# A change to a kernel

A Trainium2 kernel in Tile for eight cores. Each change is traced through the code before it is run; then its result is given, and at the end why.

## The inputs

From the reference program:

~~~python
kernel_name = 'mk_metaformer_d1_conv_nhwc128_321da1'
~~~

The reference program's inputs, by name, type and shape, before any split over the cores:

~~~text
x: bfloat16 [16, 128, 128, 128]
L0_conv_wq: bfloat16 [128, 128]
L0_conv_bq: bfloat16 [128]
L0_conv_wk: bfloat16 [128, 128]
L0_conv_bk: bfloat16 [128]
L0_conv_wv: bfloat16 [128, 128]
L0_conv_bv: bfloat16 [128]
L0_conv_wo: bfloat16 [128, 128]
L0_conv_bo: bfloat16 [128]
L0_conv_gamma: bfloat16 [128]
L0_conv_beta: bfloat16 [128]
L0_ffn_gate_w: bfloat16 [64, 128]
L0_ffn_gate_b: bfloat16 [64]
L0_ffn_weight1: bfloat16 [64, 129, 512]
L0_ffn_weight2: bfloat16 [64, 513, 128]
~~~

## The kernel

This version passes the check below.

~~~python
import numpy as np
from concourse import mybir, bass
from concourse.libnrt import PhysicalAddress
import concourse.replica_groups as rg
ALL = ("core_a", "core_b", "hbm")
P = 128
H = 128
W = 128
E = 64
F32 = mybir.dt.float32
BF = mybir.dt.bfloat16
I32 = mybir.dt.int32
U32 = mybir.dt.uint32
AF = mybir.ActivationFunctionType
OP = mybir.AluOpType
NT = 16384
NG = 16
GH = 8
def input_shard_spec():
    return {
        "x": (ALL, None, None, None),
        "L0_ffn_weight1": (ALL, None, None),
        "L0_ffn_weight2": (ALL, None, None),
    }
def _route(arm, r):
    dst = arm.logical - arm.logical % 8 + r
    ph = rg.logical_to_physical_core_id(dst, node_id_4=arm.node_id_4, trn_type="TRN2")
    pa = PhysicalAddress.from_phys(ph, node_id=arm.node_id_4)
    return pa.pnc, pa.rid, rg.get_dma_mask_from_physical(arm.pa.phys, ph)
def _mask_of(arm, src):
    base = arm.logical - arm.logical % 8
    a = rg.logical_to_physical_core_id(base + src, node_id_4=arm.node_id_4, trn_type="TRN2")
    b = rg.logical_to_physical_core_id(base, node_id_4=arm.node_id_4, trn_type="TRN2")
    return bin(rg.get_dma_mask_from_physical(a, b)).count("1")
def kernel(tc, ins, outs):
    nc = tc.nc
    x, out = ins["x"], outs[0]
    pid = nc.partition_id()
    v, s, g, te, sy = nc.vector, nc.scalar, nc.gpsimd, nc.tensor, nc.sync
    iota_np = np.tile(np.arange(128, dtype=np.float32), (128, 1))
    ident_np = np.eye(128, dtype=np.float32)
    hb = np.arange(128) // 16
    mask_np = np.where(hb[:, None] == hb[None, :], 0.0, -1e30).astype(np.float32)
    off_np = np.zeros((128, 64), np.float32)
    for q in range(8):
        off_np[:64, q * 8:q * 8 + 8] = 16 * q
        off_np[64:, q * 8:q * 8 + 8] = 16 * q + 1
    const_np = np.concatenate([iota_np, ident_np, mask_np, off_np, np.triu(np.ones((128, 128), np.float32), 1)], axis=1)
    const_d = nc.inline_tensor(const_np)
    from contextlib import ExitStack
    with ExitStack() as es:
        cp = es.enter_context(tc.sbuf_pool(name="const", bufs=1))
        big = es.enter_context(tc.sbuf_pool(name="big", bufs=1))
        wk = es.enter_context(tc.sbuf_pool(name="work", bufs=2))
        w1p = es.enter_context(tc.sbuf_pool(name="work1", bufs=1))
        sqp = es.enter_context(tc.sbuf_pool(name="sqp", bufs=3))
        sm = es.enter_context(tc.sbuf_pool(name="small", bufs=2))
        dr = es.enter_context(tc.tile_pool(name="dram", bufs=1, space=bass.MemoryType.DRAM))
        pst = es.enter_context(tc.psum_pool(name="pst", bufs=2))
        psq = es.enter_context(tc.psum_pool(name="psq", bufs=2))
        psl = es.enter_context(tc.psum_pool(name="psl", bufs=1))
        psm = es.enter_context(tc.psum_pool(name="psm", bufs=2))
        X = [big.tile([P, H, W], BF, name=f"X{b}") for b in range(2)]
        xhp = es.enter_context(tc.sbuf_pool(name="xhp", bufs=2))
        XH = [xhp.tile([P, H, W], BF, name=f"XH{b}", tag="xh") for b in range(2)]
        tdram = dr.tile([2 * NT, W], BF, name="tdram")
        land = dr.tile([7, 8, P, 32 * W], BF, name="land")
        for c in range(8):
            sy.dma_start(out=X[0][:, 16 * c:16 * c + 16, :], in_=x[0, :, 16 * c:16 * c + 16, :])
        s.preload_act_table_set("natural_log_exp_and_others")
        cst = cp.tile([P, 576], F32, name="cst")
        s.dma_start(out=cst[:], in_=const_d[:, :])
        iota, identf, hmask, offt = cst[:, 0:128], cst[:, 128:256], cst[:, 256:384], cst[:, 384:448]
        ident = cp.tile([P, P], BF, name="ident")
        v.tensor_copy(ident[:], identf)
        wall = cp.tile([P, 4, P], BF, name="wall")
        for i, n in enumerate(("wq", "wk", "wv", "wo")):
            s.dma_start(out=wall[:, i, :], in_=ins["L0_conv_" + n][:, :])
        gwn = cp.tile([E, W], BF, name="gwn")
        s.dma_start(out=gwn[:], in_=ins["L0_ffn_gate_w"][:, :])
        qk_b = cp.tile([1, 2, P], BF, name="qkb")
        s.dma_start(out=qk_b[:, 0, :], in_=ins["L0_conv_bq"][:].unsqueeze(0))
        s.dma_start(out=qk_b[:, 1, :], in_=ins["L0_conv_bk"][:].unsqueeze(0))
        gb = cp.tile([P, 2, W], BF, name="gb")
        s.dma_start(out=gb[:, 0, :], in_=ins["L0_conv_gamma"][:].partition_broadcast(P))
        s.dma_start(out=gb[:, 1, :], in_=ins["L0_conv_beta"][:].partition_broadcast(P))
        for c in range(8):
            sy.dma_start(out=X[1][:, 16 * c:16 * c + 16, :], in_=x[1, :, 16 * c:16 * c + 16, :])
        b1n = cp.tile([8, 512], BF, name="b1n")
        b2n = cp.tile([8, P], BF, name="b2n")
        s.dma_start(out=b1n[:], in_=ins["L0_ffn_weight1"][:, 128, :])
        s.dma_start(out=b2n[:], in_=ins["L0_ffn_weight2"][:, 512, :])
        wT = cp.tile([P, 3, P], BF, name="wT")
        for j, i in enumerate((0, 1, 3)):
            pt = pst.tile([P, 1024], BF, name="pt")
            te.transpose(pt[:, :P], wall[:, i, :], ident[:])
            v.tensor_copy(wT[:, j, :], pt[:, :P])
        gwT = cp.tile([P, E], BF, name="gwT")
        gmn = cp.tile([E, 1], F32, name="gmn")
        v.tensor_reduce(gmn[:], gwn[:], mybir.AxisListType.X, OP.add)
        v.tensor_scalar(gmn[:], gmn[:], 1.0 / 128, None, OP.mult)
        gwc = cp.tile([E, W], BF, name="gwc")
        v.tensor_scalar(gwc[:], gwn[:], gmn[:], None, OP.subtract)
        pt = pst.tile([P, 1024], BF, name="pt")
        te.transpose(pt[:, :E], gwc[:], ident[:E, :E])
        v.tensor_copy(gwT[:], pt[:, :E])
        b1T = cp.tile([P, 8, 4], F32, name="b1T")
        b2T = cp.tile([P, 8], F32, name="b2T")
        pt = pst.tile([P, 1024], BF, name="pt")
        for j in range(4):
            te.transpose(pt[:, 8 * j:8 * j + 8], b1n[:].rearrange("e (p j) -> e j p", j=4)[:, j, :], ident[:8, :8])
        te.transpose(pt[:, 32:40], b2n[:], ident[:8, :8])
        v.tensor_copy(b1T[:].rearrange("p e j -> p j e"), pt[:, 0:32].rearrange("p (j e) -> p j e", j=4))
        v.tensor_copy(b2T[:], pt[:, 32:40])
        def stats(st, n, eps, tag, pp=P):
            d = sm.tile([pp, n], F32, name="d_" + tag)
            vv = sm.tile([pp, n], F32, name="v_" + tag)
            rs = sm.tile([pp, n], F32, name="r_" + tag)
            mn = sm.tile([pp, n], F32, name="m_" + tag)
            v.tensor_tensor(d[:], st[:, :, 1], st[:, :, 4], OP.subtract)
            v.tensor_tensor(vv[:], st[:, :, 2], st[:, :, 5], OP.add)
            v.scalar_tensor_tensor(d[:], d[:], 32.0, d[:], OP.mult, OP.mult)
            v.tensor_tensor(vv[:], vv[:], d[:], OP.add)
            s.activation(rs[:], vv[:], AF.Ln, bias=epsc[0:pp, eps:eps + 1], scale=1.0 / 128)
            s.activation(rs[:], rs[:], AF.Exp, scale=-0.5)
            v.tensor_tensor(mn[:], st[:, :, 1], st[:, :, 4], OP.add)
            v.scalar_tensor_tensor(mn[:], mn[:], -0.5, rs[:], OP.mult, OP.mult)
            return mn, rs
        a1o = [cp.tile([P, 8, 8], BF, name=f"a1o{b}") for b in range(2)]
        a2o = [cp.tile([P, 8, 8], BF, name=f"a2o{b}") for b in range(2)]
        pland = [cp.tile([P, 8, 520], BF, name=f"pland{b}") for b in range(2)]
        cand = []
        cc = es.enter_context(tc.collective(
            replica_groups=[list(range(8))],
            shared_outs=[land[:]] + [t[:] for t in a1o + a2o + pland], sems=14))
        def send_part(st):
            b, h0 = st // 4, (st % 4) * 32
            for arm in tc.SwitchCoreId([mybir.EngineType.Pool], n=128):
                r = arm.logical % 8
                if r == 0:
                    if st == 0:
                        cc.wait_entry_barrier(synchronizes=[land[:, 0]])
                    cc.wait_inc(cc.sems[st], sum(_mask_of(arm, k) for k in range(1, 8)), acquire=[land[:, st]])
                else:
                    pp, rid, m = _route(arm, 0)
                    cc.remote_dma(land[r - 1, st], X[b][:, h0:h0 + 32, :].rearrange("p h w -> p (h w)"),
                                  remote_sem=cc.sems[st], pid=pp, routing_id=rid, dma_engine_mask=m)
            with tc.If(pid == 0):
                qs = [sy.dma_start(out=out[b, :, h0:h0 + 32, :], in_=X[b][:, h0:h0 + 32, :])]
                for k in range(1, 8):
                    qs.append(sy.dma_start(out=out[2 * k + b, :, h0:h0 + 32, :].rearrange("c h w -> c (h w)"), in_=land[k - 1, st]))
                for n in range(2, 8):
                    tc.add_manual_dep(qs[n].ins, qs[n - 2].ins.name,
                                      mybir.DependencyInfo(mybir.DependencyClass.Sync, mybir.DependencyReason.DATA),
                                      reason="two stores in flight, so that other transfers of this core are not queued behind many")
        epsc = cp.tile([P, 2], F32, name="epsc")
        v.memset(epsc[:, 0:1], 1e-6)
        v.memset(epsc[:, 1:2], 1e-5)
        onec = cp.tile([P, 2], BF, name="onec")
        v.memset(onec[:, 0:1], 1.0)
        v.memset(onec[:, 1:2], 1.0 / 128)
        tri = cp.tile([P, P], BF, name="tri")
        v.tensor_copy(tri[:], cst[:, 448:576])
        S1 = [dict(), dict()]
        def s1_stats(b, q):
            st = sm.tile([P, 16, 6], F32, name="st1")
            for i in range(16):
                v.bn_stats(st[:, i, :], X[b][:, 16 * q + i, :])
            S1[b][q] = stats(st, 16, 0, "a")
        def s1_norm(b, q):
            mn, rs = S1[b][q]
            for i in range(16):
                h = 16 * q + i
                if b == 0 and i % 5 >= 3:
                    s.activation(XH[b][:, h, :], X[b][:, h, :], AF.Identity, bias=mn[:, i:i + 1], scale=rs[:, i:i + 1])
                else:
                    v.tensor_scalar(XH[b][:, h, :], X[b][:, h, :], rs[:, i:i + 1], mn[:, i:i + 1], OP.mult, OP.add)
            g.tensor_tensor(X[b][:, 16 * q:16 * q + 16, :], X[b][:, 16 * q:16 * q + 16, :],
                            gb[:, 1, :].unsqueeze(1).broadcast_to([P, 16, W]), OP.add)
        def s1_gram(b, q):
            if q == 0:
                S1[b]["G"] = psm.tile([P, 512], F32, name="G", tag="st")
            G = S1[b]["G"]
            for k in range(2):
                g0 = 16 * q + 8 * k
                pt = pst.tile([P, 1024], BF, name="pt")
                for i in range(8):
                    te.transpose(pt[:, i * P:(i + 1) * P], XH[b][:, g0 + i, :], ident[:])
                xt = wk.tile([P, 1024], BF, name="xt")
                if b == 1 or k == 1:
                    s.copy(xt[:], pt[:])
                else:
                    v.tensor_copy(xt[:], pt[:])
                for i in range(8):
                    te.matmul(G[:, :P], lhsT=xt[:, i * P:(i + 1) * P], rhs=xt[:, i * P:(i + 1) * P],
                              start=(g0 + i == 0), stop=(g0 + i == H - 1))
        def attn(G):
            Gs = w1p.tile([P, P], BF, name="Gs")
            v.tensor_copy(Gs[:], G[:, :P])
            sp = psm.tile([P, 512], F32, name="sp", tag="st")
            te.matmul(sp[:, 0:P], lhsT=Gs[:], rhs=wT[:, 0, :], start=True, stop=True)
            T1 = w1p.tile([P, P], BF, name="T1")
            v.tensor_copy(T1[:], sp[:, 0:P])
            bqs = sm.tile([1, P], BF, name="bqs")
            v.tensor_scalar(bqs[:], qk_b[:, 0, :], float(NT), None, OP.mult)
            sp = psm.tile([P, 512], F32, name="sp", tag="st")
            te.matmul(sp[:, 0:P], lhsT=T1[:], rhs=wT[:, 1, :], start=True, stop=False)
            te.matmul(sp[:, 0:P], lhsT=bqs[:], rhs=qk_b[:, 1, :], start=False, stop=True)
            am = w1p.tile([P, P], F32, name="am")
            v.tensor_tensor(am[:], sp[:, 0:P], hmask, OP.add)
            nm = sm.tile([P, 1], F32, name="nm")
            v.tensor_reduce(nm[:], am[:], mybir.AxisListType.X, OP.max)
            v.tensor_scalar(nm[:], nm[:], -1.0 / 128, None, OP.mult)
            A = w1p.tile([P, P], F32, name="A")
            zz = sm.tile([P, 1], F32, name="zz")
            s.activation(A[:], am[:], AF.Exp, bias=nm[:], scale=1.0 / 128, accum_out=zz[:])
            v.reciprocal(zz[:], zz[:])
            Ab = w1p.tile([P, P], BF, name="Ab")
            v.tensor_scalar(Ab[:], A[:], zz[:], None, OP.mult)
            sp = psm.tile([P, 512], F32, name="sp", tag="st")
            te.matmul(sp[:, 0:P], lhsT=Ab[:], rhs=wT[:, 2, :], start=True, stop=True)
            U = w1p.tile([P, P], BF, name="U")
            v.tensor_copy(U[:], sp[:, 0:P])
            sp = psm.tile([P, 512], F32, name="sp", tag="st")
            te.matmul(sp[:, 0:P], lhsT=wall[:, 2, :], rhs=U[:], start=True, stop=True)
            MT = wk.tile([P, P], BF, name="MT")
            v.tensor_copy(MT[:], sp[:, 0:P])
            return MT
        def stage2(b, MT, hooks):
            cd = big.tile([P, 136], F32, name=f"cand{b}")
            ci = big.tile([P, 64], U32, name=f"ci{b}")
            cand.append((cd, ci))
            sq, rs2, u, tt, sqt, rs3, SL, LT = {}, {}, {}, {}, {}, {}, {}, {}
            def p0a(i):
                sq[i] = sqp.tile([P, 16, P], BF, name="sq")
                for n in range(4):
                    po = psq.tile([P, 512], F32, name="mm")
                    for k in range(4):
                        te.matmul(po[:, k * P:(k + 1) * P], lhsT=XH[b][:, 16 * i + 4 * n + k, :], rhs=MT[:], start=True, stop=True)
                    s.activation(sq[i][:, 4 * n:4 * n + 4, :].rearrange("p h c -> p (h c)"), po[:], AF.Square, scale=float(128 ** -0.5))
            def tr(i):
                tt[i] = wk.tile([P, 16, P], BF, name="tt")
                sqt[i] = sqp.tile([P, 16, P], BF, name="sqt", tag="sq")
                for n in range(2):
                    pt = pst.tile([P, 1024], BF, name="pt")
                    for k in range(8):
                        te.transpose(pt[:, k * P:(k + 1) * P], X[b][:, 16 * i + 8 * n + k, :], ident[:])
                    v.tensor_copy(tt[i][:, 8 * n:8 * n + 8, :].rearrange("p h c -> p (h c)"), pt[:])
            def sqs(i):
                for n in range(2):
                    s.activation(sqt[i][:, 8 * n:8 * n + 8, :].rearrange("p h c -> p (h c)"),
                                 tt[i][:, 8 * n:8 * n + 8, :].rearrange("p h c -> p (h c)"), AF.Square)
            def p0b(i):
                ss = psm.tile([P, 512], F32, name="ss", tag="st")
                for k in range(16):
                    te.matmul(ss[:, k:k + 1], lhsT=sq[i][:, k, :], rhs=onec[:, 0:1], start=True, stop=True)
                rs2[i] = sm.tile([P, 16], F32, name="rs2")
                s.activation(rs2[i][:], ss[:, 0:16], AF.Ln, bias=epsc[:, 1:2])
                s.activation(rs2[i][:], rs2[i][:], AF.Exp, scale=-0.5)
            def p3a(i):
                SL[i] = w1p.tile([P, 16, E], F32, name="SL")
                for n in range(2):
                    L = psq.tile([P, 512], F32, name="mm")
                    for k in range(8):
                        te.matmul(L[:, k * E:(k + 1) * E], lhsT=tt[i][:, 8 * n + k, :], rhs=gwT[:], start=True, stop=True)
                    v.tensor_tensor(SL[i][:, 8 * n:8 * n + 8, :], L[:].rearrange("p (h e) -> p h e", e=E),
                                    rs3[i][:, 8 * n:8 * n + 8].unsqueeze(2).broadcast_to([P, 8, E]), OP.mult)
                LT[i] = psl.tile([P, 1024], F32, name="LT")
                for k in range(8):
                    te.transpose(LT[i][:, k * P:(k + 1) * P], SL[i][:, 2 * k:2 * k + 2, :].rearrange("p h e -> p (h e)"), identf)
            def p3b(i):
                v.max(cd[:, 8 * i:8 * i + 8], LT[i][:])
                v.max_index(ci[:, 8 * i:8 * i + 8], cd[:, 8 * i:8 * i + 8], LT[i][:])
            def p1(i, ns):
                if 0 in ns:
                    u[i] = wk.tile([P, 16, W], BF, name="u")
                for n in ns:
                    po = psq.tile([P, 512], F32, name="mm")
                    te.matmul(po[:], lhsT=MT[:], rhs=XH[b][:, 16 * i + 4 * n:16 * i + 4 * n + 4, :].rearrange("p h w -> p (h w)"), start=True, stop=True)
                    if b == 1 and n == 1:
                        v.tensor_tensor(u[i][:, 4 * n:4 * n + 4, :], po[:].rearrange("p (h w) -> p h w", w=W),
                                        rs2[i][:, 4 * n:4 * n + 4].unsqueeze(2).broadcast_to([P, 4, W]), OP.mult)
                        continue
                    for k in range(4):
                        s.activation(u[i][:, 4 * n + k, :], po[:, k * P:(k + 1) * P], AF.Copy, scale=rs2[i][:, 4 * n + k:4 * n + k + 1])
                if 3 in ns:
                    g.tensor_tensor(u[i][:], u[i][:], gb[:, 0, :].unsqueeze(1).broadcast_to([P, 16, W]), OP.mult)
            def p2b(i):
                S = psm.tile([P, 512], F32, name="S3", tag="st")
                for z, src in enumerate((tt[i], sqt[i])):
                    for k in range(16):
                        te.matmul(S[:, z * 16 + k:z * 16 + k + 1], lhsT=src[:, k, :], rhs=onec[:, 1:2], start=True, stop=True)
                m3 = sm.tile([P, 2, 16], F32, name="m3")
                v.tensor_copy(m3[:], S[:, 0:32].rearrange("p (z c) -> p z c", z=2))
                q3 = sm.tile([P, 16], F32, name="q3")
                v.tensor_tensor(q3[:], m3[:, 0, :], m3[:, 0, :], OP.mult)
                v.tensor_tensor(q3[:], m3[:, 1, :], q3[:], OP.subtract)
                v.tensor_scalar(q3[:], q3[:], 0.0, None, OP.max)
                rs3[i] = sm.tile([P, 16], F32, name="rs3")
                s.activation(rs3[i][:], q3[:], AF.Ln, bias=epsc[:, 1:2])
                s.activation(rs3[i][:], rs3[i][:], AF.Exp, scale=-0.5)
            def ex(i):
                nq = sm.tile([P, 1], F32, name="nq")
                v.tensor_scalar(nq[:], cd[:, 8 * i:8 * i + 1], -1.0, None, OP.mult)
                ej = w1p.tile([P, 1024], BF, name="ej")
                s.activation(ej[:], LT[i][:], AF.Exp, bias=nq[:], accum_out=cd[:, 128 + i:129 + i])
            def p1b(i):
                xs = X[b][:, 16 * i:16 * i + 16, :]
                v.tensor_tensor(xs, xs, u[i][:], OP.add)
                g.dma_start(out=tdram[b * NT:(b + 1) * NT, :].rearrange("(c h) w -> c h w", c=P)[:, 16 * i:16 * i + 16, :], in_=xs)
                if i % 2 == 1:
                    send_part(4 * b + i // 2)
            def at(f, i, *r):
                if 0 <= i < 8:
                    f(i, *r)
            for it in range(10):
                at(p0a, it)
                if b == 0:
                    at(lambda q: s1_stats(1, q), it)
                at(p0b, it)
                at(p1, it, (0, 1))
                at(p1b, it - 1)
                at(p3a, it - 2)
                at(tr, it - 1)
                at(sqs, it - 1)
                at(p3b, it - 2)
                at(p1, it, (2, 3))
                at(p2b, it - 1)
                at(ex, it - 2)
                if b == 0:
                    at(lambda q: s1_norm(1, q), it - 1)
                    at(lambda q: s1_gram(1, q), it - 1)
                if it in hooks:
                    hooks[it]()
            finish_cand(b)
        def finish_cand(b):
            cd, ci = cand[b]
            hi = sm.tile([P, 64], I32, name="hi")
            lo = sm.tile([P, 64], I32, name="lo")
            cii = ci[:].bitcast(I32)
            v.tensor_scalar(hi[:], cii, 127, 7, OP.bitwise_and, OP.logical_shift_left)
            v.tensor_scalar(lo[:], cii, 7, 1, OP.logical_shift_right, OP.logical_shift_left)
            hf = sm.tile([P, 64], F32, name="hf")
            lf = sm.tile([P, 64], F32, name="lf")
            v.tensor_copy(hf[:], hi[:])
            v.tensor_copy(lf[:], lo[:])
            v.scalar_tensor_tensor(hf[:], hf[:], float(b * NT), offt, OP.add, OP.add)
            v.tensor_tensor(cd[:, 64:128], hf[:], lf[:], OP.add)
        fp = es.enter_context(tc.sbuf_pool(name="ffn", bufs=1))
        scratch = {}
        weights = {}
        def carver(flat, o):
            pos = [o]
            def carve(n, dt):
                m = n if dt == BF else 2 * n
                a = flat[:, pos[0]:pos[0] + m]
                pos[0] += m
                return a if dt == BF else a.bitcast(dt)
            return carve
        def open_scratch(b):
            FB = xhp.tile([P, H, W], BF, name=f"FB{b}", tag="xh")
            flat = FB[:].rearrange("p h w -> p (h w)")
            if b == 0:
                w1 = flat[:, 0:4096].rearrange("p (e h) -> p e h", e=8)
                w2 = flat[:, 4096:8192].rearrange("p (e j o) -> p e j o", e=8, j=4)
                g.dma_start(out=w1, in_=ins["L0_ffn_weight1"][:, 0:128, :].rearrange("e d h -> d e h"))
                g.dma_start(out=w2, in_=ins["L0_ffn_weight2"][:, 0:512, :].rearrange("e (p j) o -> p e j o", j=4))
                weights["w1"], weights["w2"] = w1, w2
            scratch[b] = carver(flat, 8192)
        N6 = 64
        FS = [dict(), dict()]
        def ffn1(b):
            D, carve, cd = FS[b], scratch[b], cand[b][0]
            C = fp.tile([N6, 2, 136], F32, name=f"C{b}")
            v.tensor_copy(C[:, 0, :], cd[0:64, :])
            g.dma_start(out=C[:, 1, :], in_=cd[64:128, :])
            Vc = fp.tile([N6, 128], F32, name="Vc")
            v.tensor_copy(Vc[:].rearrange("p (a k) -> p a k", a=2), C[:, :, 0:64])
            v8 = fp.tile([N6, 8], F32, name=f"v8{b}")
            p8 = fp.tile([N6, 8], U32, name="p8")
            v.max(v8[:], Vc[:])
            v.max_index(p8[:], v8[:], Vc[:])
            pf = fp.tile([N6, 8], F32, name="pf")
            v.tensor_copy(pf[:], p8[:])
            tokc = fp.tile([N6, 128], F32, name="tokc")
            v.tensor_copy(tokc[:].rearrange("p (a k) -> p a k", a=2), C[:, :, 64:128])
            tokf = fp.tile([N6, 8], F32, name=f"tokf{b}")
            for k in range(8):
                jk = sm.tile([N6, 128], F32, name="jk")
                v.scalar_tensor_tensor(jk[:], iota[0:N6], pf[:, k:k + 1], tokc[:], OP.is_equal, OP.mult, accum_out=tokf[:, k:k + 1])
            tokd = fp.tile([N6, 8], U32, name=f"tokd{b}")
            v.tensor_copy(tokd[:], tokf[:])
            gr = carve(1024, BF)[0:N6].rearrange("p (k w) -> p k w", k=8)
            for k in range(8):
                g.indirect_dma_start(out=gr[:, k, :], out_offset=None, in_=tdram[:, :],
                                     in_offset=bass.IndirectOffsetOnAxis(ap=tokd[:, k:k + 1], axis=0))
            n8 = fp.tile([N6, 1], F32, name=f"n8{b}")
            v.tensor_scalar(n8[:], v8[:, 0:1], -1.0, None, OP.mult)
            em = fp.tile([N6, 2, 8], F32, name="em")
            s.activation(em[:], C[:, :, 0:64].rearrange("p a (q k) -> p a q k", k=8)[:, :, :, 0], AF.Exp, bias=n8[:])
            Z = fp.tile([N6, 1], F32, name="Z")
            ej2 = fp.tile([N6, 2, 8], F32, name="ej2")
            v.scalar_tensor_tensor(ej2[:], em[:], 1.0, C[:, :, 128:136], OP.mult, OP.mult, accum_out=Z[:])
            v.reciprocal(Z[:], Z[:])
            tv = fp.tile([N6, 8], F32, name=f"tv{b}")
            s.activation(tv[:], v8[:], AF.Exp, bias=n8[:])
            v.tensor_scalar(tv[:], tv[:], Z[:], None, OP.mult)
            st = fp.tile([N6, 8, 6], F32, name="stg")
            for k in range(8):
                v.bn_stats(st[:, k, :], gr[:, k, :])
            mn, rs = stats(st, 8, 1, "g", N6)
            a8 = fp.tile([N6, 8], F32, name="a8")
            v.tensor_tensor(a8[:], rs[:], tv[:], OP.mult)
            am8 = fp.tile([N6, 8], F32, name="am8")
            bs = fp.tile([N6, 1], F32, name="bs")
            v.scalar_tensor_tensor(am8[:], mn[:], 1.0, tv[:], OP.mult, OP.mult, accum_out=bs[:])
            acc = fp.tile([N6, W], F32, name="acc")
            v.tensor_scalar(acc[:], gr[:, 0, :], a8[:, 0:1], bs[:], OP.mult, OP.add)
            for k in range(1, 8):
                v.scalar_tensor_tensor(acc[:], gr[:, k, :], a8[:, k:k + 1], acc[:], OP.mult, OP.add)
            pb = fp.tile([N6, W], BF, name="pb")
            v.tensor_copy(pb[:], acc[:])
            pt = pst.tile([P, 1024], BF, name="pt")
            te.transpose(pt[:, :N6], pb[:], ident[:N6, :N6])
            a1i = fp.tile([P, 8, 8], BF, name=f"a1i{b}")
            v.tensor_copy(a1i[:], pt[:, :N6].rearrange("p (s e) -> p s e", s=8))
            inc = cc.remote_dma_broadcast_einops(a1o[b][:], a1i[:], remote_sem=cc.sems[8 + b], rearrange="R P S F -> S P R F")
            cc.wait_inc(cc.sems[8 + b], inc, acquire=[a1o[b][:]])
            area1 = carve(1280, F32)
            tkb = area1[0:N6, 0:512].rearrange("p (k s) -> p k s", k=8)
            v.tensor_copy(tkb, tokf[:].unsqueeze(2).broadcast_to([N6, 8, N6]))
            ir = area1[0:N6, 512:1024].rearrange("p (k s) -> p k s", k=8)
            pr = psq.tile([P, 512], F32, name="mm")
            for k in range(8):
                te.matmul(pr[0:N6, k * N6:(k + 1) * N6], lhsT=tkb[:, k, :], rhs=identf[0:N6, 0:N6], start=True, stop=True)
            s.copy(ir, pr[0:N6, :].rearrange("p (k s) -> p k s", k=8))
            EQ = carve(4096, BF)[0:N6].rearrange("p (a k s) -> p a k s", a=8, k=8)
            for k in range(8):
                v.tensor_scalar(EQ[:, k, :, :], ir, tokf[:, k:k + 1], None, OP.is_equal)
            EQd = area1[:, 1024:1280].bitcast(BF)[0:N6].rearrange("p (k s) -> p k s", k=8)
            for k in range(8):
                v.tensor_tensor(EQd[:, k, :], EQ[:, k, k, :], tri[0:N6, 0:N6], OP.mult)
            dp = psm.tile([P, 512], F32, name="dp", tag="st")
            for k in range(8):
                for k2 in range(k):
                    te.matmul(dp[0:N6, k:k + 1], lhsT=EQ[:, k2, k, :], rhs=onec[0:N6, 0:1], start=(k2 == 0), stop=False)
                te.matmul(dp[0:N6, k:k + 1], lhsT=EQd[:, k, :], rhs=onec[0:N6, 0:1], start=(k == 0), stop=True)
            dup = fp.tile([N6, 8], F32, name=f"dup{b}")
            v.tensor_scalar(dup[:], dp[0:N6, 0:8], 32768.0, None, OP.mult)
            D.update(gr=gr, tv=tv, EQ=EQ, dup=dup, tokd=tokd, area1=area1)
        def ffn2(b):
            D = FS[b]
            w1, w2 = weights["w1"], weights["w2"]
            ph = psm.tile([P, 512], F32, name="ph", tag="st")
            for e in range(8):
                for j in range(4):
                    te.matmul(ph[:, (e * 4 + j) * 8:(e * 4 + j) * 8 + 8],
                              lhsT=w1[:, e, :].rearrange("d (p j) -> d j p", j=4)[:, j, :],
                              rhs=a1o[b][:, :, e], start=True, stop=True)
            hs = D["area1"][:, 0:256].rearrange("p (k r) -> p k r", r=8)
            v.tensor_tensor(hs, ph[:, 0:256].rearrange("p (k r) -> p k r", r=8),
                            b1T[:].rearrange("p e j -> p (e j)").unsqueeze(2).broadcast_to([P, 32, 8]), OP.add)
            hg = D["area1"][:, 256:384].bitcast(BF).rearrange("p (k r) -> p k r", r=8)
            ge = s.activation(hg, hs, AF.Gelu)
            pl = s.preload_act_table_set("natural_log_exp_and_others")
            tc.add_manual_dep(pl.ins, ge.ins.name, mybir.DependencyInfo(mybir.DependencyClass.NoSync, mybir.DependencyReason.DATA), reason="table back for exp and ln")
            py = psm.tile([P, 512], F32, name="py", tag="st")
            for e in range(8):
                for j in range(4):
                    te.matmul(py[:, e * 8:e * 8 + 8], lhsT=w2[:, e, j, :], rhs=hg[:, e * 4 + j, :], start=(j == 0), stop=(j == 3))
            a2i = fp.tile([P, 8, 8], BF, name=f"a2i{b}")
            v.tensor_tensor(a2i[:].rearrange("p r e -> p e r"), py[:, 0:64].rearrange("p (e r) -> p e r", e=8),
                            b2T[:].unsqueeze(2).broadcast_to([P, 8, 8]), OP.add)
            inc = cc.remote_dma_broadcast_einops(a2o[b][:], a2i[:], remote_sem=cc.sems[10 + b], rearrange="R P S F -> S P R F")
            cc.wait_inc(cc.sems[10 + b], inc, acquire=[a2o[b][:]])
        def ffn3(b):
            D = FS[b]
            gr, tv, EQ = D["gr"], D["tv"], D["EQ"]
            pt = pst.tile([P, 1024], BF, name="pt")
            te.transpose(pt[:N6, :P], a2o[b][:].rearrange("p s e -> p (s e)"), ident[:])
            ys = fp.tile([N6, P], F32, name="ys")
            v.tensor_copy(ys[:], pt[:N6, :P])
            Vk = D["area1"].bitcast(BF)[0:N6, 0:1024].rearrange("p (k s) -> p k s", k=8)
            for k in range(8):
                v.tensor_scalar(Vk[:, k, :], ys[:], tv[:, k:k + 1], None, OP.mult)
            fin = D["area1"][:, 512:1280].bitcast(BF)[0:N6, 0:1040].rearrange("p (n f) -> p n f", n=2)
            for n in range(2):
                pf2 = psq.tile([P, 512], F32, name="mm")
                for k in range(4):
                    for k2 in range(8):
                        te.matmul(pf2[0:N6, k * P:(k + 1) * P], lhsT=EQ[:, k2, 4 * n + k, :], rhs=Vk[:, k2, :], start=(k2 == 0), stop=(k2 == 7))
                v.tensor_tensor(fin[:, n, 0:512], pf2[0:N6, :], gr[:, 4 * n:4 * n + 4, :].rearrange("p k w -> p (k w)"), OP.add)
            th = fp.tile([N6, 2, 8], I32, name="th")
            v.tensor_scalar(th[:, 0, :], D["tokd"][:].bitcast(I32), 7, None, OP.logical_shift_right)
            v.tensor_scalar(th[:, 1, :], D["tokd"][:].bitcast(I32), 127, None, OP.bitwise_and)
            thf = fp.tile([N6, 2, 8], F32, name="thf")
            v.tensor_copy(thf[:], th[:])
            v.tensor_tensor(thf[:, 0, :], thf[:, 0, :], D["dup"][:], OP.max)
            for n in range(2):
                v.tensor_copy(fin[:, n, 512:520].rearrange("p (a k) -> p a k", a=2), thf[:, :, 4 * n:4 * n + 4])
            for arm in tc.SwitchCoreId([mybir.EngineType.Pool], n=128):
                r = arm.logical % 8
                if r == 0:
                    cc.wait_inc(cc.sems[12 + b], 2 * sum(_mask_of(arm, k) for k in range(1, 8)), acquire=[pland[b][:, 0:7, :]])
                else:
                    pp, rid, m = _route(arm, 0)
                    for n in range(2):
                        cc.remote_dma(pland[b][64 * n:64 * n + 64, r - 1, :], fin[:, n, :], remote_sem=cc.sems[12 + b],
                                      pid=pp, routing_id=rid, dma_engine_mask=m)
            for n in range(2):
                g.dma_start(out=pland[b][64 * n:64 * n + 64, 7, :], in_=fin[:, n, :])
        orows = out[:, :, :, :].rearrange("b c h w -> (b c h) w")
        def scatter(b, ks):
            with tc.If(pid == 0):
                idx = fp.tile([P, 8, 4], U32, name=f"idx{b}")
                for k in ks:
                    hl = pland[b][:, (k + 7) % 8, 512:520]
                    ihl = sm.tile([P, 4], F32, name="ihl")
                    v.tensor_scalar(ihl[:], hl[:, 0:4], 128.0, float(k * 2 * NT), OP.mult, OP.add)
                    v.tensor_tensor(idx[:, k, :], ihl[:], hl[:, 4:8], OP.add)
                for k in ks:
                    for j in range(4):
                        q = g.indirect_dma_start(out=orows, out_offset=bass.IndirectOffsetOnAxis(ap=idx[:, k, j:j + 1], axis=0),
                                                 in_=pland[b][:, (k + 7) % 8, j * W:(j + 1) * W], in_offset=None, oob_is_err=False)
                        tc.declare_no_dep(q.ins, group="scatter", reason="rows of distinct tokens")
                        tc.add_to_no_dep_group("scatter", q.ins)
        ms = {"engines": {mybir.EngineType.PE, mybir.EngineType.Activation, mybir.EngineType.DVE}}
        with tc.manual_schedule(**ms):
            for q in range(9):
                if q < 8:
                    s1_stats(0, q)
                if q > 0:
                    s1_norm(0, q - 1)
                    s1_gram(0, q - 1)
            MT = attn(S1[0]["G"])
            stage2(0, MT, {})
        open_scratch(0)
        with tc.manual_schedule(**ms):
            MT = attn(S1[1]["G"])
            stage2(1, MT, {1: lambda: ffn1(0), 5: lambda: ffn2(0), 8: lambda: ffn3(0)})
        open_scratch(1)
        ffn1(1)
        scatter(0, range(8))
        ffn2(1)
        ffn3(1)
        scatter(1, range(8))
~~~

## The check

Each version is built for the chip and then run in the instruction-level simulator with its race detector on. The run must end, and the outputs must be finite and agree with the reference within bounds. A version can fail by a data race, a semaphore race, a deadlock, NaN or inf, wrong values, a read of memory that it has not written, or a refusal by the build. The simulator fills memory that was never written with NaN and refuses most reads of bytes that still belong to an earlier tile. Tile gives a tile its slot at its first write; tiles of one tag take their slots in the order in which the code first writes them, while other ready work may be reordered; a deadlock over slots is found when the kernel is built. The race detector takes semaphore waits and drains, with what follows from them, as order. Queue order serves between TensorE's matmuls and transposes, except in the row-tile case below; on another engine it does not order a compute instruction's write after an earlier compute instruction's read, whatever the distance. It also counts as data races, when nothing orders them, two engines on one PSUM bank and 32-partition quadrant, reads included; two matmuls from different row tiles of one tiling mode into one bank and quadrant; and two Pool instructions in which different Q7 cores both read or both write the same 16 partitions, the cores being counted from each operand's start partition. A wait on an engine's compute instruction covers its earlier compute instructions. Most reads of SBUF or PSUM bytes last written under another tensor's name are refused, padding included.

## Change 1, to the kernel above

~~~diff
--- before.py
+++ after.py
@@ -59,6 +59,7 @@
         pst = es.enter_context(tc.psum_pool(name="pst", bufs=2))
         psq = es.enter_context(tc.psum_pool(name="psq", bufs=2))
         psl = es.enter_context(tc.psum_pool(name="psl", bufs=1))
+        psL = psq
         psm = es.enter_context(tc.psum_pool(name="psm", bufs=2))
         X = [big.tile([P, H, W], BF, name=f"X{b}") for b in range(2)]
         xhp = es.enter_context(tc.sbuf_pool(name="xhp", bufs=2))
@@ -162,16 +163,18 @@
         tri = cp.tile([P, P], BF, name="tri")
         v.tensor_copy(tri[:], cst[:, 448:576])
         S1 = [dict(), dict()]
-        def s1_stats(b, q):
+        def s1_bn(b, q):
             st = sm.tile([P, 16, 6], F32, name="st1")
             for i in range(16):
                 v.bn_stats(st[:, i, :], X[b][:, 16 * q + i, :])
-            S1[b][q] = stats(st, 16, 0, "a")
+            S1[b][q] = st
+        def s1_stats(b, q):
+            S1[b][q] = stats(S1[b][q], 16, 0, "a")
         def s1_norm(b, q):
             mn, rs = S1[b][q]
             for i in range(16):
                 h = 16 * q + i
-                if b == 0 and i % 5 >= 3:
+                if b == 0 and i % 9 >= 4:
                     s.activation(XH[b][:, h, :], X[b][:, h, :], AF.Identity, bias=mn[:, i:i + 1], scale=rs[:, i:i + 1])
                 else:
                     v.tensor_scalar(XH[b][:, h, :], X[b][:, h, :], rs[:, i:i + 1], mn[:, i:i + 1], OP.mult, OP.add)
@@ -187,7 +190,7 @@
                 for i in range(8):
                     te.transpose(pt[:, i * P:(i + 1) * P], XH[b][:, g0 + i, :], ident[:])
                 xt = wk.tile([P, 1024], BF, name="xt")
-                if b == 1 or k == 1:
+                if True:
                     s.copy(xt[:], pt[:])
                 else:
                     v.tensor_copy(xt[:], pt[:])
@@ -230,7 +233,7 @@
             cd = big.tile([P, 136], F32, name=f"cand{b}")
             ci = big.tile([P, 64], U32, name=f"ci{b}")
             cand.append((cd, ci))
-            sq, rs2, u, tt, sqt, rs3, SL, LT = {}, {}, {}, {}, {}, {}, {}, {}
+            sq, rs2, u, tt, sqt, rs3, SL, LT, Lq = {}, {}, {}, {}, {}, {}, {}, {}, {}
             def p0a(i):
                 sq[i] = sqp.tile([P, 16, P], BF, name="sq")
                 for n in range(4):
@@ -257,14 +260,19 @@
                 rs2[i] = sm.tile([P, 16], F32, name="rs2")
                 s.activation(rs2[i][:], ss[:, 0:16], AF.Ln, bias=epsc[:, 1:2])
                 s.activation(rs2[i][:], rs2[i][:], AF.Exp, scale=-0.5)
-            def p3a(i):
+            def p3l(i):
+                Lq[i] = []
+                for n in range(2):
+                    L = psL.tile([P, 512], F32, name="L", tag="mm")
+                    Lq[i].append(L)
+                    for k in range(8):
+                        te.matmul(L[:, k * E:(k + 1) * E], lhsT=tt[i][:, 8 * n + k, :], rhs=gwT[:], start=True, stop=True)
+            def p3s(i):
                 SL[i] = w1p.tile([P, 16, E], F32, name="SL")
                 for n in range(2):
-                    L = psq.tile([P, 512], F32, name="mm")
-                    for k in range(8):
-                        te.matmul(L[:, k * E:(k + 1) * E], lhsT=tt[i][:, 8 * n + k, :], rhs=gwT[:], start=True, stop=True)
-                    v.tensor_tensor(SL[i][:, 8 * n:8 * n + 8, :], L[:].rearrange("p (h e) -> p h e", e=E),
+                    v.tensor_tensor(SL[i][:, 8 * n:8 * n + 8, :], Lq[i][n][:].rearrange("p (h e) -> p h e", e=E),
                                     rs3[i][:, 8 * n:8 * n + 8].unsqueeze(2).broadcast_to([P, 8, E]), OP.mult)
+            def p3t(i):
                 LT[i] = psl.tile([P, 1024], F32, name="LT")
                 for k in range(8):
                     te.transpose(LT[i][:, k * P:(k + 1) * P], SL[i][:, 2 * k:2 * k + 2, :].rearrange("p h e -> p (h e)"), identf)
@@ -277,7 +285,7 @@
                 for n in ns:
                     po = psq.tile([P, 512], F32, name="mm")
                     te.matmul(po[:], lhsT=MT[:], rhs=XH[b][:, 16 * i + 4 * n:16 * i + 4 * n + 4, :].rearrange("p h w -> p (h w)"), start=True, stop=True)
-                    if b == 1 and n == 1:
+                    if b == 1 and n % 2 == 1:
                         v.tensor_tensor(u[i][:, 4 * n:4 * n + 4, :], po[:].rearrange("p (h w) -> p h w", w=W),
                                         rs2[i][:, 4 * n:4 * n + 4].unsqueeze(2).broadcast_to([P, 4, W]), OP.mult)
                         continue
@@ -314,22 +322,28 @@
                 if 0 <= i < 8:
                     f(i, *r)
             for it in range(10):
+                if b == 0:
+                    at(lambda q: s1_bn(1, q), it)
                 at(p0a, it)
+                at(p0b, it)
+                if b == 0:
+                    at(lambda q: s1_gram(1, q), it - 2)
+                at(p1, it, (0, 1))
+                at(p3l, it - 2)
+                at(p1b, it - 1)
+                at(p3s, it - 2)
+                at(p1, it, (2,))
+                at(tr, it - 1)
+                at(p1, it, (3,))
+                at(p3t, it - 2)
+                at(sqs, it - 1)
+                at(p3b, it - 2)
                 if b == 0:
                     at(lambda q: s1_stats(1, q), it)
-                at(p0b, it)
-                at(p1, it, (0, 1))
-                at(p1b, it - 1)
-                at(p3a, it - 2)
-                at(tr, it - 1)
-                at(sqs, it - 1)
-                at(p3b, it - 2)
-                at(p1, it, (2, 3))
                 at(p2b, it - 1)
                 at(ex, it - 2)
                 if b == 0:
                     at(lambda q: s1_norm(1, q), it - 1)
-                    at(lambda q: s1_gram(1, q), it - 1)
                 if it in hooks:
                     hooks[it]()
             finish_cand(b)
@@ -526,12 +540,16 @@
                         tc.add_to_no_dep_group("scatter", q.ins)
         ms = {"engines": {mybir.EngineType.PE, mybir.EngineType.Activation, mybir.EngineType.DVE}}
         with tc.manual_schedule(**ms):
+            s1_bn(0, 0)
             for q in range(9):
                 if q < 8:
                     s1_stats(0, q)
+                if q < 7:
+                    s1_bn(0, q + 1)
                 if q > 0:
-                    s1_norm(0, q - 1)
                     s1_gram(0, q - 1)
+                if q < 8:
+                    s1_norm(0, q)
             MT = attn(S1[0]["G"])
             stage2(0, MT, {})
         open_scratch(0)
~~~

### Trace

1. The diff in order.
- `psL = psq`: an alias, no new pool.
- `s1_bn` split from `s1_stats`: tag `st1` in `sm` (2 slots); `S1[b][q]` holds first the bn tile, then `(mn, rs)`.
- `i % 9 >= 4`: which engine normalizes rows of `XH[0]`.
- `if True`: all `xt` copies go to ScalarE.
- `p3a` becomes `p3l` (two L tiles, tag `mm`), `p3s` (`SL`) and `p3t` (`LT`).
- `n % 2 == 1`: group 3 of `u` for b=1 also goes to VectorE.
- Stage2 loop reordered: bn first, gram two iterations back, `p1` in three parts.
- Prologue: bn one chunk ahead, gram before norm.

2. Space. The `mm` tag keeps shape [128,512] fp32, one bank. PSUM is pst 2 + psq 2 + psl 2 (1024 fp32 is two banks) + psm 2 = 8 banks, unchanged. No SBUF tag is added or enlarged.

3. Does the prologue read a dict entry in the wrong form? Before the loop, `s1_bn(0, 0)` stores the tile. q=0: `s1_stats(0,0)` replaces it with the pair; `s1_bn(0,1)` stores tile 1; no gram; `s1_norm(0,0)` unpacks the pair. q=1: stats 1, bn 2, gram 0, norm 1. q=7: stats 7, no bn, gram 6, norm 7. q=8: gram 7 only. Every gram follows its norm, and `S1[0]["G"]` is complete, with stop at row 127, before `attn`. Tile `st1` of chunk q+1 is written after the reads of chunk q, so two slots suffice.

4. Does the in-place beta add in `s1_norm` spoil a later bn? It changes X rows 16q..16q+15 only, after norm q has read them; bn q was traced an iteration earlier. bn q+1 reads other rows. The dependency is on overlapping bytes of one tile, so Tile waits on it. Closed.

5. Stage2(0), image 1. it=0: bn 0, stats 0. it=1: bn 1, stats 1, norm 0. it=2: bn 2, gram 0, stats 2, norm 1. it=7: bn 7, gram 5, stats 7, norm 6. it=8: gram 6, norm 7. it=9: gram 7. All eight chunks enter G. The pair tiles `m_a` and `r_a` have two slots: stats(it) takes the slot of chunk it-2, last read by norm(it-2) in iteration it-1. The two live pairs fit.

6. Does G starve the `st` tag in psm? G is first written at it=2, after ss 0, ss 1, S3 0 and ss 2. ss 2 is read by `s.activation(rs2[i][:], ss[:, 0:16]...)`, traced before gram, so a slot comes free on its own. After that ss and S3 alternate in the other slot, each consumed before the next is written: ss(3) read by ScalarE, S3(2) by `v.tensor_copy(m3[:]...)`. G is released by `v.tensor_copy(Gs[:], G[:, :P])` in `attn`, before its second `sp`. Its neighbour `start=True` matmuls are in another bank, so, by the Trainium skill's PSUM page on zero regions, they do not clear G's bits.

7. Can two live L tiles block PE? Iteration it=4: `p1(4,(0,1))` writes po0 and po1 into the two slots; their readers (four ScalarE activations, and for b=1 the VectorE multiply of n=1) are traced at once. `p3l(2)` writes L0 when po0 is free and L1 when po1 is free. Next comes `p1b(3)`, with no psq tile, then `p3s(2)`, reading L0 and L1. Only then does `p1(4,(2,))` ask for a slot, that of L0, and n=3 that of L1.
VectorE's order up to `p3s` is bn, the n=1 multiply, the `p1b` add, `p3s`. The `p1b` add waits on Pool's `u[3]` multiply, whose inputs were made in it=3. `p3s` waits on `rs3[2]`, made in `p2b(2)` at it=3. Neither waits on anything later on PE, so no cycle forms.

8. Is the rest of the interleave free of cycles? PE after L: n=2, tr's transposes, n=3, `p3t`. VectorE after `p3s`: two tr copies (pst slots free in pairs), for b=1 the n=3 multiply, then `p3b`. ScalarE: n=2 activations, n=3 for b=0, sqs. Each consumer follows its producer in trace order, and each tile's readers are written before the request that needs its slot, so a single order of all instructions satisfies every wait. `p0b` then gram: the PE matmul into G waits on xt from ScalarE, whose earlier work is squares and the Ln/Exp of ss, all fed by earlier PE work. Closed.

9. Single-slot tiles. SL(it-2) is written in `p3s` after `p3t(it-3)` read the old one. LT(it-2) is written after `p3b` and `ex` of it-3 in the previous iteration. `tt` has two slots: tr(it-1) needs that of tt(it-3), last read by `p3l(it-3)` at it-1. sq/sqt first writes keep the order p0a(it), sqs(it-1), with sqt consumed by `p2b` in the same iteration. `u[it]` takes the slot of u[it-2], freed by `p1b(it-2)` at it-1.

10. `p1` split in three: `if 0 in ns` allocates `u` once; `if 3 in ns` follows the loop, so the `continue` for n=3 only skips the activations and the Pool multiply still runs after all four groups. The VectorE form for n=3 has one PSUM input, `po`, and one SBUF input at partition 0, writing bf16 to SBUF; PSUM write rules do not apply.

11. Does tr still see the finished X? `p1b(it-1)` precedes `tr(it-1)`; its store and `send_part` keep their sequence. The L tiles live across `tc.If` there hold only PE output and are read later by VectorE; the If blocks touch sync and Pool work and no psq bank.

12. Bank conflicts: each po, L, pt and LT has its own bank, and the PE write of the next tenant waits on release. L's eight matmuls write disjoint 64-column ranges, each started and stopped. Hooks for b=1 run at the end of an iteration, after all psq readers, so `pr` and `pf2` find slots.

13. Values: the `i % 9` split and `if True` only move the same affine or copy between engines, both with fp32 internal computation; `Identity` was already in use. Edge trips it=8 and it=9 run `p3l(6)` and `p3l(7)` with `rs3` present.

14. Forecast: no fault stands. The riskiest new access is the pair of L tiles filling both `mm` slots; it closes because `at(p3s, it - 2)` precedes `at(p1, it, (2,))`. A pass is expected.

Verdict before the run: it passes the check (chance of passing: 90 in 100).

### Result

The version passed the check.

## Why change 1 passed

A near version deadlocked:

~~~text
concourse.bass_interp.DeadlockException: Deadlock detected!
Tile FB0_3589 (needed by I-3590, InstDMACopy from kernel.py::379) is waiting for a slot of tag 'xh' of pool 'xhp' (bufs=2); all of that tag's slots are held by XH0_139, XH1_140.
Tile mm_1342 (needed by I-1343, InstMatmult from kernel.py::287) is waiting for a slot of tag 'mm' (without tag= or offset=, a tile's tag is its name) of pool 'psq' (bufs=2); all of that tag's slots are held by L_1264, L_1273.
If the tiles on a line above must be live at the same time, raise bufs= for their tag or give some of them another tag.
[cut]
~~~

From that version to this one:

~~~diff
--- before.py
+++ after.py
@@ -326,11 +326,12 @@
                     at(lambda q: s1_bn(1, q), it)
                 at(p0a, it)
-                at(p3l, it - 2)
                 at(p0b, it)
                 if b == 0:
                     at(lambda q: s1_gram(1, q), it - 2)
-                at(p1, it, (0, 1, 2))
+                at(p1, it, (0, 1))
+                at(p3l, it - 2)
                 at(p1b, it - 1)
                 at(p3s, it - 2)
+                at(p1, it, (2,))
                 at(tr, it - 1)
                 at(p1, it, (3,))
~~~

The easiest place to break was tag `mm` of `psq`, which has two slots. `p3l` now fills both with L tiles, and nothing releases them until `p3s` multiplies them into `SL`. Any `p1` matmul written between the two asks for a third slot.

In the near version `at(p3l, it - 2)` came right after `p0a`, and `at(p1, it, (0, 1, 2))` followed it, ahead of `p3s`. The message shows the outcome: `mm_1342`, needed by an `InstMatmult`, waits while both slots are held by `L_1264, L_1273`. Under `manual_schedule` PE, Activation and DVE keep the written order. `p3s` on VectorE comes after the `p1b` add, which reads `u[it-1]` and needs nothing blocked. So this add alone does not show what keeps `p3s` from running and freeing the two slots. The message names the held slots and the waiting matmul; the edge that closes the cycle is not printed. The `FB0` line is likely a consequence, since XH0 cannot be released while stage2 is stuck.

Here `at(p1, it, (0, 1))` precedes `p3l`, its two tiles are read by activations or the n=1 multiply, and `at(p1, it, (2,))` stands after `at(p3s, it - 2)`, so every slot has its reader written before the next request. The rule is from the message: all slots of the tag held.

On a chip. No chip run of this version is shown, and a pass in the simulator leaves that open.

The trace in hindsight. The forecast was right. Step 7 decided it: po0 and po1 are consumed, L0 and L1 take both slots, `p3s` reads them, and only then does n=2 ask for one. Step 14 names the same line.

Step 6 holds: `p2b(0)` runs at it=1 and `p0b(2)` at it=2 before `s1_gram(1, 0)`, so G is first written after ss 0, ss 1, S3 0 and ss 2, and S3(1) is the first tile to follow it.

Step 7 is loose in two places. Its VectorE order lists both bn and the n=1 multiply, but bn runs only for b=0 and that multiply only for b=1. For b=0, po0 and po1 are read by eight activations, four each. Step 12 gives LT one bank, while it spans two, as step 2 says. The conclusions stand.

The result settles the doubt over the two L tiles and the single-slot `SL` and `LT`.

To carry over. When a split moves a PSUM tile's reader away from its writer under a fixed engine order, count the slots of its tag between the two and check that every other tile of that tag first written there finds a slot that is free or whose readers are written earlier.
